# A change to a kernel

A Trainium2 kernel in raw Bass. Each change is traced through the code before it is run; then its result is given, and at the end why.

## The inputs

The reference program's inputs, by name, type and shape:

~~~text
dense_ctx: float32 [2048, 16]
ids: int32 [2048, 40]
tbl_0: float32 [1000, 32]
tbl_1: float32 [1250, 32]
tbl_2: float32 [1000, 32]
tbl_3: float32 [12500, 32]
tbl_4: float32 [1000, 32]
tbl_5: float32 [125000, 32]
tbl_6: float32 [12500, 32]
tbl_7: float32 [1000, 32]
tbl_8: float32 [1000, 32]
tbl_9: float32 [12500, 32]
tbl_10: float32 [12500, 32]
tbl_11: float32 [1000, 32]
tbl_12: float32 [125000, 32]
tbl_13: float32 [1000, 32]
tbl_14: float32 [125000, 32]
tbl_15: float32 [1250, 32]
tbl_16: float32 [125000, 32]
tbl_17: float32 [1250, 32]
tbl_18: float32 [1000, 32]
tbl_19: float32 [1250, 32]
tbl_20: float32 [1000, 32]
tbl_21: float32 [125000, 32]
tbl_22: float32 [125000, 32]
tbl_23: float32 [1000, 32]
tbl_24: float32 [12500, 32]
tbl_25: float32 [125000, 32]
tbl_26: float32 [1000, 32]
tbl_27: float32 [12500, 32]
tbl_28: float32 [1250, 32]
tbl_29: float32 [12500, 32]
tbl_30: float32 [1250, 32]
tbl_31: float32 [1000, 32]
tbl_32: float32 [1000, 32]
tbl_33: float32 [1000, 32]
tbl_34: float32 [1000, 32]
tbl_35: float32 [1250, 32]
tbl_36: float32 [1000, 32]
tbl_37: float32 [1250, 32]
tbl_38: float32 [1000, 32]
tbl_39: float32 [1250, 32]
W_top1: float32 [796, 512]
b_top1: float32 [512]
W_top2: float32 [512, 256]
b_top2: float32 [256]
W_top3: float32 [256, 1]
L0_rec_W: float32 [780, 32, 32]
~~~

## The kernel

This version passes the check below.

~~~python
from contextlib import ExitStack
import numpy as np
import concourse.bass as bass
from concourse import mybir
F32 = mybir.dt.float32
BF16 = mybir.dt.bfloat16
I32 = mybir.dt.int32
I16 = mybir.dt.int16
ACT = mybir.ActivationFunctionType
ALU = mybir.AluOpType
PART = 128
BATCH, FIELDS, EMB, DENSE = 2048, 40, 32, 16
HID1, HID2 = 512, 256
CHUNK = 512
CHUNKS = BATCH // CHUNK
Q = PART // EMB
GROUPS = FIELDS // Q
GATHERS = CHUNK // EMB
PAIRS = FIELDS * (FIELDS - 1) // 2
QUADS = GROUPS * (GROUPS + 1) // 2
TOTAL = CHUNKS * QUADS
PER_KT = EMB // Q
KT = -(-QUADS // PER_KT)
DENSE_ROW = Q * (PER_KT - 1)
M1, M2 = HID1 // PART, HID2 // PART
ROW_SLOTS, ET_SLOTS, PROD_SLOTS = 6, 13, 3
PAIR_BANKS = 3
TRANSPOSE_AHEAD = 2
SUMS_BEHIND = 2
LOADS = [(0, 3), (3, 10), (10, 21), (21, 36), (36, QUADS)]
SPLITS = [(0, 0), (1, 0), (0, 1), (1, 1), (2, 0), (2, 1)]
ROUNDS = [(0, 0), (1, 0), (0, 1), (1, 1), (2, 0), (2, 1)]
LAYERS = [(KT, M1), (M1, M2), (M2, 1)]
MLP_OUTS = M1 + M2 + 1
MLP_STEPS = [(layer_, m_, k_) for layer_, (ins_, outs_) in enumerate(LAYERS)
             for m_ in range(outs_) for k_ in range(ins_)]
def mlp_out(layer, m):
    return sum(outs for _, outs in LAYERS[:layer]) + m
HOT_ROWS = 1000
HOT_FIELDS = [0, 2, 4, 7, 8, 11, 13, 18, 20, 23, 26, 31]
PERM = HOT_FIELDS + [f for f in range(FIELDS) if f not in HOT_FIELDS]
HOT_GROUPS = len(HOT_FIELDS) // Q
HOT_COUNT = (3, 3, 2, 3)
HOTS = [(t, g) for t in range(CHUNKS) for g in range(HOT_COUNT[t])]
GATHERED = [(t, g) for t in range(CHUNKS) for g in range(HOT_COUNT[t], GROUPS)]
UNITS, PARTS_OF = 8, 3
HOT_SLOTS = 4
def quad(n):
    g = max(g for g in range(GROUPS) if g * (g + 1) // 2 <= n)
    return g, n - g * (g + 1) // 2
def quad_of(g, c):
    return g * (g + 1) // 2 + c
def plan_sides():
    sides = {(t, n): [] for t in range(CHUNKS) for n in range(QUADS)}
    for u in range(UNITS):
        sides[0, u // 3].append(("hot", 2, u))
    for t in range(CHUNKS):
        mlp = [("mlp",) + step for step in MLP_STEPS] if t > 0 else []
        ahead = [[("hot", h, u) for u in range(UNITS)] for h, (t_, _) in enumerate(HOTS) if t_ == t + 1]
        first = LAYERS[0][0] * LAYERS[0][1]
        work = mlp[:first] + sum(ahead[:1], []) + mlp[first:] + sum(ahead[1:], [])
        costs = [SIDE_COST[item[0]] for item in work]
        a, b = SIDE_QUADS[t > 0]
        done = 0
        for n in range(a, b, SIDE_STEP):
            share = sum(costs) * min(1.0, (n + SIDE_STEP - a) / (b - a))
            while done < len(work) and (sum(costs[:done + 1]) <= share + 1e-6 or n + SIDE_STEP >= b):
                sides[t, n].append(work[done])
                done += 1
        assert done == len(work)
    return sides
SIDE_COST = {"mlp": 0.9, "hot": 0.7}
SIDE_QUADS = [(12, 54), (3, 53)]
SIDE_STEP = 2
SIDES = plan_sides()
def use_of(t, item):
    return ("hot", item[1]) if item[0] == "hot" else ("mlp", t - 1, mlp_out(item[1], item[2]))
USES = [("hot", 0), ("hot", 1)]
for (t_, n_), items_ in sorted(SIDES.items()):
    for item_ in items_:
        if use_of(t_, item_) not in USES:
            USES.append(use_of(t_, item_))
USE_BEFORE = dict(zip(USES[1:], USES))
FIRST_UNIT = {item[1]: at for at, items in SIDES.items() for item in items if item[0] == "hot" and item[2] == 0}
SHORTENED_AT = {(t, max(0, n - 5)): h for h, (t, n) in FIRST_UNIT.items() if h > 2}
assert len(SHORTENED_AT) == len(HOTS) - 3
def wait(engine, semaphore, count):
    if count > 0:
        engine.wait_ge(semaphore, count)
def hots_until(t, g):
    return sum(h <= (t, g) for h in HOTS)
def gathered_until(t, g):
    return sum(h <= (t, g) for h in GATHERED)
def rows_of(g, c):
    return range(Q) if c < g else range(1, Q)
def first_of_sum(kt, r):
    return next(n for n in range(kt * PER_KT, QUADS) if r in rows_of(*quad(n)))
def last_of_sum(kt, r):
    return [n for n in range(kt * PER_KT, min((kt + 1) * PER_KT, QUADS)) if r in rows_of(*quad(n))][-1]
def build(nc, ids, bases, table, hot_ids, hot_table, dense, wt, w1, b1, w2, b2, w3, out):
    ctx = ExitStack()
    with ctx:
        def sb(name, shape, dt=F32):
            return ctx.enter_context(nc.sbuf_tensor(name, shape, dt))
        def sem(name):
            return ctx.enter_context(nc.semaphore(name))
        weights = sb("weights", [PART, QUADS, PART])
        rows = sb("rows", [PART, ROW_SLOTS, CHUNK])
        eT = sb("eT", [PART, ET_SLOTS, CHUNK])
        prods = sb("prods", [PART, PROD_SLOTS, Q, CHUNK])
        zs = sb("zs", [PART, 2, KT, CHUNK])
        h1s = sb("h1s", [PART, M1, CHUNK])
        h2s = sb("h2s", [PART, M2, CHUNK])
        y_row = sb("y_row", [1, CHUNK])
        w1s = sb("w1s", [PART, KT, HID1])
        w2s = sb("w2s", [PART, M1, HID2])
        w3s = sb("w3s", [PART, M2])
        b1s = sb("b1s", [PART, M1])
        b2s = sb("b2s", [PART, M2])
        idx = sb("idx", [PART, GROUPS, CHUNKS, GATHERS], I32)
        base = sb("base", [PART, GROUPS], I32)
        dense_s = sb("dense_s", [DENSE, CHUNK])
        ids32 = sb("ids32", [PART, Q, CHUNK], I32)
        ids16 = sb("ids16", [PART, 2, Q, CHUNK], I16)
        code = sb("code", [PART, UNITS], I32)
        hot = sb("hot", [PART, HOT_SLOTS, Q, CHUNK], BF16)
        parts = sb("parts", [PART, HOT_GROUPS, PARTS_OF, Q * UNITS * EMB], BF16)
        select = sb("select", [PART, EMB + DENSE_ROW])
        place = sb("place", [DENSE, Q, EMB])
        tps = ctx.enter_context(nc.psum_tensor("tps", [PART, PAIR_BANKS, 2, CHUNK], F32))
        zps = ctx.enter_context(nc.psum_tensor("zps", [PART, CHUNK], F32))
        mlp_ps = ctx.enter_context(nc.psum_tensor("mlp_ps", [PART, CHUNK], F32))
        spare = zs[:, :, :, :].rearrange("p a k c -> p (a k c)")
        group_cols = Q * UNITS * EMB
        raw_parts = [spare[:, g * group_cols:(g + 1) * group_cols] for g in range(HOT_GROUPS)]
        spare_ids = spare[:, HOT_GROUPS * group_cols:HOT_GROUPS * group_cols + Q * CHUNK].bitcast(I32)
        wide_ids = [spare_ids if h == 1 else ids32[:, :, :].rearrange("p q c -> p (q c)") for h in range(len(HOTS))]
        between_banks = [mlp_ps[:, :]] * MLP_OUTS
        last_banks = [mlp_ps[:, :]] + [tps[:, at // 2, at % 2, :] for at in range(MLP_OUTS - 1)]
        ids_loaded = sem("ids_loaded")
        ids_based = sem("ids_based")
        rows_gathered = [sem(f"rows_gathered{s}") for s in range(ROW_SLOTS)]
        w_loaded = [sem(f"w_loaded{s}") for s in range(len(LOADS))]
        hot_ids_loaded = [sem(f"hot_ids_loaded{s}") for s in range(2)]
        hot_table_loaded = [sem(f"hot_table_loaded{g}") for g in range(HOT_GROUPS)]
        ids_short = sem("ids_short")
        rounded = sem("rounded")
        remainder = sem("remainder")
        hot_made = sem("hot_made")
        hot_used = sem("hot_used")
        hot_drained = sem("hot_drained")
        code_built = sem("code_built")
        consts_built = sem("consts_built")
        place_built = sem("place_built")
        mlp_loaded = sem("mlp_loaded")
        dense_loaded = sem("dense_loaded")
        transposed = sem("transposed")
        t_filled = sem("t_filled")
        multiplied = sem("multiplied")
        reduced = sem("reduced")
        z_drained = sem("z_drained")
        mlp_filled = sem("mlp_filled")
        mlp_drained = sem("mlp_drained")
        y_stored = sem("y_stored")
        gather_order = list(dict.fromkeys(g for _, g in GATHERED))
        def based_at(g):
            return gather_order.index(g) + 1
        def slot_free(engine, k):
            if k >= ET_SLOTS:
                t, g = divmod(k - ET_SLOTS, GROUPS)
                engine.wait_ge(multiplied, 2 * (t * QUADS + quad_of(GROUPS - 1, g) + 1))
        def group_there(engine, t, g):
            if g < HOT_COUNT[t]:
                engine.wait_ge(hot_drained, hots_until(t, g))
            else:
                engine.wait_ge(transposed, gathered_until(t, g))
        block = ctx.enter_context(nc.Block())
        @block.sync
        def _(sp):
            def load_ids(h):
                t, g = HOTS[h]
                src = hot_ids[g, t].partition_broadcast(PART)
                sp.dma_start(wide_ids[h], src).then_inc(hot_ids_loaded[h % 2], 16)
            def load_dense(t):
                wait(sp, reduced, (t - 1) * QUADS + PER_KT * (KT - 1) + 1)
                sp.dma_start(dense_s[:, :], dense[:, t * CHUNK:(t + 1) * CHUNK]).then_inc(dense_loaded, 16)
            sp.dma_start(idx[:], ids).then_inc(ids_loaded, 16)
            sp.dma_start(base[:], bases).then_inc(ids_loaded, 16)
            load_ids(0)
            sp.dma_start(raw_parts[0], hot_table[:, 0]).then_inc(hot_table_loaded[0], 16)
            load_ids(1)
            for g in range(1, HOT_GROUPS):
                sp.dma_start(raw_parts[g], hot_table[:, g]).then_inc(hot_table_loaded[g], 16)
            for t in range(CHUNKS):
                load_dense(t)
                for h in range(2, len(HOTS)):
                    if max(0, HOTS[h][0] - 1) == t:
                        sp.wait_ge(ids_short, h if h > 2 else 1)
                        load_ids(h)
        @block.gpsimd
        def _(pool):
            pool.iota(code[:, :], pattern=[[1, UNITS]], base=0, channel_multiplier=UNITS).then_inc(code_built, 1)
            pool.memset(place[:, :, :], 0.0).then_inc(place_built, 1)
            pool.wait_ge(place_built, 1)
            pool.affine_select(out=place[:, :, DENSE_ROW:], in_=place[:, :, DENSE_ROW:], compare_op=ALU.not_equal,
                               fill=1.0, base=0, pattern=[[-Q, Q], [-1, Q]],
                               channel_multiplier=1).then_inc(place_built, 1)
            for k, (t, g) in enumerate(GATHERED):
                wait(pool, ids_based, based_at(g))
                wait(pool, transposed, k - ROW_SLOTS + 1)
                for m in range(GATHERS):
                    pool.indirect_dma_start(
                        rows[:, k % ROW_SLOTS, m * EMB:(m + 1) * EMB], None, table,
                        bass.IndirectOffsetOnAxis(ap=idx[:, g, t, m:m + 1], axis=0),
                    ).then_inc(rows_gathered[k % ROW_SLOTS], 16)
        @block.scalar
        def _(act):
            def split_at(g, part):
                return SPLITS.index((g, part)) + 1
            def drain_z(t, kt):
                act.wait_ge(reduced, t * QUADS + min((kt + 1) * PER_KT, QUADS))
                act.activation(zs[:, t % 2, kt, :], zps[:, :], ACT.Copy).then_inc(z_drained, 1)
            def drain_mlp(t, banks, layer, m):
                out_tile = mlp_out(layer, m)
                act.wait_ge(mlp_filled, t * MLP_OUTS + out_tile + 1)
                if layer < 2:
                    dst, bias = [(h1s, b1s), (h2s, b2s)][layer]
                    act.activation(dst[:, m, :], banks[out_tile], ACT.Relu,
                                   bias=bias[:, m:m + 1]).then_inc(mlp_drained, 1)
                else:
                    wait(act, y_stored, t * 16)
                    act.activation(y_row[:, :], banks[out_tile][0:1, :], ACT.Copy).then_inc(mlp_drained, 1)
                    act.wait_ge(mlp_drained, t * MLP_OUTS + MLP_OUTS)
                    act.dma_start(out[0:1, t * CHUNK:(t + 1) * CHUNK], y_row[:, :]).then_inc(y_stored, 16)
            def shorten(h):
                act.wait_ge(hot_ids_loaded[h % 2], 16 * (h // 2 + 1))
                wait(act, hot_made, (h - 1) * UNITS)
                act.activation(ids16[:, h % 2].rearrange("p q c -> p (q c)"), wide_ids[h],
                               ACT.Copy).then_inc(ids_short, 1)
            def round_part(g, part):
                if part == 0:
                    act.wait_ge(hot_table_loaded[g], 16)
                else:
                    act.wait_ge(remainder, split_at(g, part - 1))
                act.activation(parts[:, g, part, :], raw_parts[g], ACT.Copy).then_inc(rounded, 1)
            def drain_hot(h):
                t, g = HOTS[h]
                act.wait_ge(hot_used, (h + 1) * UNITS)
                slot_free(act, t * GROUPS + g)
                act.activation(eT[:, (t * GROUPS + g) % ET_SLOTS, :], mlp_ps[:, :], ACT.Copy).then_inc(hot_drained, 1)
            def load_weights(a, b):
                for (from_, to), loaded in list(zip(LOADS, w_loaded))[a:b]:
                    act.dma_start(weights[:, from_:to, :], wt[:, from_:to, :]).then_inc(loaded, 16)
            load_weights(0, 1)
            shorten(0)
            round_part(0, 0)
            load_weights(1, 2)
            shorten(1)
            round_part(1, 0)
            round_part(0, 1)
            load_weights(2, len(LOADS))
            round_part(1, 1)
            round_part(2, 0)
            round_part(2, 1)
            for dst, src in ((w1s, w1), (w2s, w2), (w3s, w3), (b1s, b1), (b2s, b2)):
                act.dma_start(dst[:], src).then_inc(mlp_loaded, 16)
            drain_hot(0)
            shorten(2)
            drain_hot(1)
            act.wait_ge(remainder, HOT_GROUPS * (PARTS_OF - 1))
            for at in range(TOTAL):
                t, n = divmod(at, QUADS)
                if (t, n) in SHORTENED_AT:
                    shorten(SHORTENED_AT[t, n])
                if at == QUADS:
                    act.wait_ge(mlp_loaded, 16 * 5)
                summed = at - SUMS_BEHIND
                if summed >= 0 and (summed % QUADS == QUADS - 1 or summed % QUADS % PER_KT == PER_KT - 1):
                    drain_z(summed // QUADS, summed % QUADS // PER_KT)
                for kind, *step in SIDES[t, n]:
                    if kind == "hot":
                        h, u = step
                        if u == UNITS - 1:
                            drain_hot(h)
                    else:
                        layer, m, k = step
                        if k == LAYERS[layer][0] - 1:
                            drain_mlp(t - 1, between_banks, layer, m)
            drain_z(CHUNKS - 1, KT - 1)
            for layer, (_, outs) in enumerate(LAYERS):
                for m in range(outs):
                    drain_mlp(CHUNKS - 1, last_banks, layer, m)
            act.wait_ge(y_stored, 16 * CHUNKS)
        @block.vector
        def _(dve):
            def rest(g, part):
                dve.wait_ge(rounded, ROUNDS.index((g, part)) + 1)
                if part == 1:
                    dve.wait_ge(remainder, SPLITS.index((g, 0)) + 1)
                dst = raw_parts[g] if part == 0 else parts[:, g, 2, :]
                dve.tensor_tensor(dst, raw_parts[g], parts[:, g, part, :], ALU.subtract).then_inc(remainder, 1)
            def make_unit(h, u):
                if u == 0:
                    dve.wait_ge(ids_short, h + 1)
                    if h == 0:
                        dve.wait_ge(code_built, 1)
                wait(dve, hot_used, h * UNITS + u - HOT_SLOTS + 1)
                dve.tensor_scalar(hot[:, (h * UNITS + u) % HOT_SLOTS], ids16[:, h % 2], code[:, u:u + 1], None,
                                  ALU.is_equal).then_inc(hot_made, 1)
            def make_units_of(at):
                for kind, *step in SIDES[divmod(at, QUADS)]:
                    if kind == "hot":
                        make_unit(*step)
            def transpose(k):
                t, g = GATHERED[k]
                dve.wait_ge(rows_gathered[k % ROW_SLOTS], (k // ROW_SLOTS + 1) * (16 * GATHERS))
                slot_free(dve, t * GROUPS + g)
                dve.transpose(eT[:, (t * GROUPS + g) % ET_SLOTS, :], rows[:, k % ROW_SLOTS, :]).then_inc(transposed, 1)
            dve.wait_ge(ids_loaded, 32)
            for g in gather_order:
                group = idx[:, g].rearrange("p t m -> p (t m)")
                dve.tensor_tensor(group, group, base[:, g:g + 1].to_broadcast([PART, CHUNKS * GATHERS]),
                                  ALU.add).then_inc(ids_based, 1)
            dve.memset(select[:, :], 0.0).then_inc(consts_built, 1)
            dve.wait_ge(consts_built, 1)
            for q in range(Q):
                dve.memset(select[EMB * q:EMB * (q + 1), DENSE_ROW + q:DENSE_ROW + q + 1],
                           1.0).then_inc(consts_built, 1)
            rest(0, 0)
            for u in range(2):
                make_unit(0, u)
            rest(1, 0)
            rest(0, 1)
            for u in range(2, UNITS):
                make_unit(0, u)
            rest(1, 1)
            for u in range(UNITS):
                make_unit(1, u)
                if u == 3:
                    rest(2, 0)
            rest(2, 1)
            make_units_of(0)
            done = 0
            for at in range(TOTAL):
                t, n = divmod(at, QUADS)
                g, c = quad(n)
                ahead = min(at + TRANSPOSE_AHEAD, TOTAL - 1)
                ahead = (ahead // QUADS, quad(ahead % QUADS)[0])
                while done < len(GATHERED) and GATHERED[done] <= ahead:
                    transpose(done)
                    done += 1
                if c == 0:
                    group_there(dve, t, g)
                wait(dve, reduced, at - PROD_SLOTS + 1)
                for half in range(2):
                    there = [r for r in rows_of(g, c) if r // 2 == half]
                    pair = (2 * at + half) % PAIR_BANKS
                    dve.wait_ge(t_filled, 2 * at + half + 1)
                    dve.tensor_tensor(prods[:, at % PROD_SLOTS, there[0]:there[-1] + 1, :],
                                      tps[:, pair, there[0] % 2:there[-1] % 2 + 1, :],
                                      eT[:, (t * GROUPS + c) % ET_SLOTS, :].unsqueeze(1).to_broadcast(
                                          [PART, len(there), CHUNK]),
                                      ALU.mult).then_inc(multiplied, 1)
                if at + 1 < TOTAL:
                    make_units_of(at + 1)
        @block.tensor
        def _(pe):
            def transform(at):
                t, n = divmod(at, QUADS)
                g, c = quad(n)
                if t == 0 and n in [a for a, _ in LOADS]:
                    pe.wait_ge(w_loaded[[a for a, _ in LOADS].index(n)], 16)
                if c == 0:
                    group_there(pe, t, g)
                wait(pe, multiplied, 2 * at - 1)
                for half in range(2):
                    for r in [r for r in rows_of(g, c) if r // 2 == half]:
                        part = slice(EMB * r, EMB * (r + 1))
                        last = pe.matmul(tps[:, (2 * at + half) % PAIR_BANKS, r % 2, :], weights[part, n, :],
                                         eT[part, (t * GROUPS + g) % ET_SLOTS, :], start=True, stop=True)
                    last.then_inc(t_filled, 1)
            def add_dense(t):
                pe.wait_ge(dense_loaded, 16 * (t + 1))
                if t == 0:
                    pe.wait_ge(place_built, 2)
                for r in range(Q):
                    pe.matmul(zps[EMB * r:EMB * (r + 1), :], place[:, r, :],
                              dense_s[:, :], start=True, stop=False)
            def reduce(at):
                t, n = divmod(at, QUADS)
                kt, slot = divmod(n, PER_KT)
                if slot == 0:
                    wait(pe, z_drained, t * KT + kt)
                    if kt == KT - 1:
                        add_dense(t)
                pe.wait_ge(multiplied, 2 * at + 2)
                for r in rows_of(*quad(n)):
                    off = DENSE_ROW - Q * slot
                    last = pe.matmul(zps[EMB * r:EMB * (r + 1), :], select[:, off:off + EMB],
                                     prods[:, at % PROD_SLOTS, r, :],
                                     start=kt < KT - 1 and n == first_of_sum(kt, r), stop=n == last_of_sum(kt, r))
                last.then_inc(reduced, 1)
            def bank_free(use):
                kind, *before = USE_BEFORE[use]
                if kind == "hot":
                    pe.wait_ge(hot_drained, before[0] + 1)
                else:
                    pe.wait_ge(mlp_drained, before[0] * MLP_OUTS + before[1] + 1)
            def look_up(h, u):
                t, g = HOTS[h]
                at = h * UNITS + u
                if u == 0 and h > 0:
                    bank_free(("hot", h))
                pe.wait_ge(hot_made, at + 1)
                for part in range(PARTS_OF):
                    if t == 0 and u == 0:
                        if part < 2:
                            pe.wait_ge(rounded, ROUNDS.index((g, part)) + 1)
                        else:
                            pe.wait_ge(remainder, SPLITS.index((g, 1)) + 1)
                    for q in range(Q):
                        col = (q * UNITS + u) * EMB
                        last = pe.matmul(mlp_ps[EMB * q:EMB * (q + 1), :], parts[:, g, part, col:col + EMB],
                                         hot[:, at % HOT_SLOTS, q, :], start=u == 0 and part == 0,
                                         stop=u == UNITS - 1 and part == PARTS_OF - 1)
                last.then_inc(hot_used, 1)
            def mlp(t, banks, layer, m, k):
                out_tile = mlp_out(layer, m)
                if k == 0 and banks is between_banks:
                    bank_free(("mlp", t, out_tile))
                if m == 0 and layer > 0:
                    pe.wait_ge(mlp_drained, t * MLP_OUTS + mlp_out(layer - 1, k) + 1)
                if layer == 0 and m == 0:
                    pe.wait_ge(z_drained, t * KT + k + 1)
                w = [w1s, w2s][layer][:, k, m * PART:(m + 1) * PART] if layer < 2 else w3s[:, k:k + 1]
                x = [zs[:, t % 2, k, :], h1s[:, k % M1, :], h2s[:, k % M2, :]][layer]
                dst = banks[out_tile] if layer < 2 else banks[out_tile][0:1, :]
                end = k == LAYERS[layer][0] - 1
                last = pe.matmul(dst, w, x, start=k == 0, stop=end)
                if end:
                    last.then_inc(mlp_filled, 1)
            for h in range(2):
                for u in range(UNITS):
                    look_up(h, u)
            pe.wait_ge(consts_built, 1 + Q)
            for at in range(TOTAL):
                t, n = divmod(at, QUADS)
                transform(at)
                if at >= SUMS_BEHIND:
                    reduce(at - SUMS_BEHIND)
                if at == QUADS:
                    pe.wait_ge(mlp_loaded, 16 * 5)
                for kind, *step in SIDES[t, n]:
                    if kind == "hot":
                        look_up(*step)
                    else:
                        mlp(t - 1, between_banks, *step)
            for at in range(TOTAL - SUMS_BEHIND, TOTAL):
                reduce(at)
            wait(pe, mlp_drained, (CHUNKS - 1) * MLP_OUTS)
            for layer, (ins, outs) in enumerate(LAYERS):
                for k in range(ins):
                    for m in range(outs):
                        mlp(CHUNKS - 1, last_banks, layer, m, k)
def kernel(**inputs):
    import concourse.bacc as bacc
    from concourse.bass_utils import run_bass_kernel_spmd
    x = {name: np.asarray(a) for name, a in inputs.items()}
    ids = x["ids"][:, PERM].reshape(CHUNKS, GATHERS, EMB, GROUPS, Q).transpose(4, 2, 3, 0, 1)
    ids = ids.reshape(PART, GROUPS, CHUNKS, GATHERS)
    tables = [x[f"tbl_{f}"] for f in range(FIELDS)]
    first = np.cumsum([0] + [len(a) for a in tables[:-1]], dtype=np.int32)
    bases = np.repeat(first[PERM].reshape(GROUPS, Q).T, EMB, axis=0)
    hot_ids = x["ids"][:, HOT_FIELDS].reshape(CHUNKS, CHUNK, HOT_GROUPS, Q).transpose(2, 0, 3, 1)
    hot_table = np.zeros((HOT_GROUPS, Q, PART * UNITS, EMB), tables[0].dtype)
    for at, f in enumerate(HOT_FIELDS):
        hot_table[at // Q, at % Q, :HOT_ROWS] = tables[f]
    hot_table = hot_table.reshape(HOT_GROUPS, Q, PART, UNITS * EMB).transpose(2, 0, 1, 3)
    number = {}
    for a in range(FIELDS):
        for b in range(a + 1, FIELDS):
            number[a, b] = len(number)
    w = x["L0_rec_W"]
    wt = np.zeros((Q, EMB, QUADS, Q, EMB), w.dtype)
    w1 = np.zeros((KT, PART, HID1), x["W_top1"].dtype)
    for n in range(QUADS):
        g, c = quad(n)
        for r in range(Q):
            for q in range(Q if c < g else r):
                a, b = PERM[c * Q + q], PERM[g * Q + r]
                k = number[min(a, b), max(a, b)]
                wt[r, :, n, q, :] = w[k].T if a < b else w[k]
                w1[n // PER_KT, EMB * r + Q * (n % PER_KT) + q] = x["W_top1"][k]
    for d in range(DENSE):
        w1[KT - 1, EMB * (d // Q) + DENSE_ROW + d % Q] = x["W_top1"][PAIRS + d]
    arrays = {
        "ids": ids,
        "bases": bases,
        "table": np.concatenate(tables),
        "hot_ids": hot_ids.reshape(HOT_GROUPS, CHUNKS, Q * CHUNK),
        "hot_table": hot_table.reshape(PART, HOT_GROUPS, Q * UNITS * EMB),
        "dense": x["dense_ctx"].T,
        "wt": wt.reshape(PART, QUADS, PART),
        "w1": w1.transpose(1, 0, 2),
        "b1": x["b_top1"].reshape(M1, PART).T,
        "w2": x["W_top2"].reshape(M1, PART, HID2).transpose(1, 0, 2),
        "b2": x["b_top2"].reshape(M2, PART).T,
        "w3": x["W_top3"].reshape(M2, PART).T,
    }
    arrays = {f"in_{name}": np.ascontiguousarray(a) for name, a in arrays.items()}
    nc = bacc.Bacc("TRN2", target_bir_lowering=False, num_devices=1)
    aps = {name: nc.dram_tensor(name, a.shape, mybir.dt.from_np(a.dtype), kind="ExternalInput").ap()
           for name, a in arrays.items()}
    out = nc.dram_tensor("out_y", (BATCH, 1), F32, kind="ExternalOutput").ap()
    build(nc, aps["in_ids"], aps["in_bases"], aps["in_table"], aps["in_hot_ids"],
          aps["in_hot_table"], aps["in_dense"], aps["in_wt"],
          aps["in_w1"], aps["in_b1"], aps["in_w2"], aps["in_b2"], aps["in_w3"], out.rearrange("b o -> o b"))
    r = run_bass_kernel_spmd(nc, [arrays], core_ids=[0])
    return r.results[0]["out_y"]
~~~

## The check

Each version is built for the chip and then run in the instruction-level simulator with its race detector on. The run must end, and the outputs must be finite and agree with the reference within bounds. A version can fail by a data race, a semaphore race, a deadlock, NaN or inf, wrong values, a read of memory that it has not written, or a refusal by the build. The simulator fills memory that was never written with NaN and refuses most reads of bytes that still belong to an earlier tile. The race detector takes semaphore waits and drains, with what follows from them, as order. Queue order serves between TensorE's matmuls and transposes, except in the row-tile case below; on another engine it does not order a compute instruction's write after an earlier compute instruction's read, whatever the distance. It also counts as data races, when nothing orders them, two engines on one PSUM bank and 32-partition quadrant, reads included; two matmuls from different row tiles of one tiling mode into one bank and quadrant; and two Pool instructions in which different Q7 cores both read or both write the same 16 partitions, the cores being counted from each operand's start partition. A wait on an engine's compute instruction covers its earlier compute instructions. Most reads of SBUF or PSUM bytes last written under another tensor's name are refused, padding included.

## Change 1, to the kernel above

~~~diff
--- before.py
+++ after.py
@@ -17,19 +17,52 @@
 GROUPS = FIELDS // Q
 GATHERS = CHUNK // EMB
 PAIRS = FIELDS * (FIELDS - 1) // 2
-QUADS = GROUPS * (GROUPS + 1) // 2
-TOTAL = CHUNKS * QUADS
 PER_KT = EMB // Q
-KT = -(-QUADS // PER_KT)
 DENSE_ROW = Q * (PER_KT - 1)
 M1, M2 = HID1 // PART, HID2 // PART
+def plan_quads():
+    def inside(g, rs):
+        others = [q for q in range(Q) if q not in rs]
+        return [(r, (g, g, tuple(sorted(rs[at + 1:] + others)))) for at, r in enumerate(rs)]
+    def packed(a, b, c, d):
+        a, b, c, d = inside(a, [0, 1, 2]), inside(b, [3, 0, 1]), inside(c, [2, 3, 0]), inside(d, [1, 2, 3])
+        return [dict(a + b[:1]), dict(b[1:] + c[:2]), dict(c[2:] + d)]
+    quads = []
+    for g in range(1, GROUPS):
+        quads += [{r: (g, c, tuple(range(Q))) for r in range(Q)} for c in range(g)]
+        if g == 1:
+            a, b = inside(0, [0, 1, 2]), inside(1, [2, 3, 0])
+            quads += [dict(a[:2] + b[:2]), dict(a[2:] + b[2:])]
+        elif (g - 1) % Q == 0:
+            quads += packed(*range(g - Q + 1, g + 1))
+    return quads
+QUAD = plan_quads()
+QUADS = len(QUAD)
+TOTAL = CHUNKS * QUADS
+KT = -(-QUADS // PER_KT)
+assert QUADS % PER_KT < PER_KT and sum(len(qs) for quad in QUAD for _, _, qs in quad.values()) == PAIRS
+def groups_of(n):
+    return {g for entry in QUAD[n].values() for g in entry[:2]}
+def first_quad(g):
+    return next(n for n in range(QUADS) if g in groups_of(n))
+def last_quad(g):
+    return [n for n in range(QUADS) if g in groups_of(n)][-1]
+def halves_of(n):
+    halves = []
+    for half in range(2):
+        there = [(r, QUAD[n][r][1]) for r in (2 * half, 2 * half + 1) if r in QUAD[n]]
+        if len(there) == 2 and there[0][1] == there[1][1]:
+            halves.append([(there[0][1], there[0][0], there[1][0])])
+        else:
+            halves.append([(c, r, r) for r, c in there])
+    assert all(halves)
+    return halves
 ROW_SLOTS, ET_SLOTS, PROD_SLOTS = 6, 13, 3
 PAIR_BANKS = 3
 TRANSPOSE_AHEAD = 2
-SUMS_BEHIND = 2
 LOADS = [(0, 3), (3, 10), (10, 21), (21, 36), (36, QUADS)]
-SPLITS = [(0, 0), (1, 0), (0, 1), (1, 1), (2, 0), (2, 1)]
-ROUNDS = [(0, 0), (1, 0), (0, 1), (1, 1), (2, 0), (2, 1)]
+SPLITS = [(0, 0), (0, 1), (1, 0), (1, 1), (2, 0), (2, 1)]
+ROUNDS = [(0, 0), (0, 1), (1, 0), (1, 1), (2, 0), (2, 1)]
 LAYERS = [(KT, M1), (M1, M2), (M2, 1)]
 MLP_OUTS = M1 + M2 + 1
 MLP_STEPS = [(layer_, m_, k_) for layer_, (ins_, outs_) in enumerate(LAYERS)
@@ -40,50 +73,53 @@
 HOT_FIELDS = [0, 2, 4, 7, 8, 11, 13, 18, 20, 23, 26, 31]
 PERM = HOT_FIELDS + [f for f in range(FIELDS) if f not in HOT_FIELDS]
 HOT_GROUPS = len(HOT_FIELDS) // Q
-HOT_COUNT = (3, 3, 2, 3)
+HOT_COUNT = (3, 3, 2, 2)
 HOTS = [(t, g) for t in range(CHUNKS) for g in range(HOT_COUNT[t])]
 GATHERED = [(t, g) for t in range(CHUNKS) for g in range(HOT_COUNT[t], GROUPS)]
 UNITS, PARTS_OF = 8, 3
 HOT_SLOTS = 4
-def quad(n):
-    g = max(g for g in range(GROUPS) if g * (g + 1) // 2 <= n)
-    return g, n - g * (g + 1) // 2
-def quad_of(g, c):
-    return g * (g + 1) // 2 + c
+def batches(steps):
+    tiles = {}
+    for step in steps:
+        tiles.setdefault(step[1:4], []).append(step)
+    cut = []
+    for tile in tiles.values():
+        starts = list(range(0, len(tile) - 1, 2))
+        cut += [tile[a:b] for a, b in zip(starts, starts[1:] + [len(tile)])]
+    return cut
 def plan_sides():
-    sides = {(t, n): [] for t in range(CHUNKS) for n in range(QUADS)}
+    sides = {at: [] for at in range(0, TOTAL, 2)}
     for u in range(UNITS):
-        sides[0, u // 3].append(("hot", 2, u))
+        if u >= HOT_SLOTS:
+            sides[0].append(("hot", 2, u))
     for t in range(CHUNKS):
-        mlp = [("mlp",) + step for step in MLP_STEPS] if t > 0 else []
-        ahead = [[("hot", h, u) for u in range(UNITS)] for h, (t_, _) in enumerate(HOTS) if t_ == t + 1]
+        mlp = [("mlp", t - 1) + step for step in MLP_STEPS] if t > 0 else []
+        ahead = [[[("hot", h, u)] for u in range(UNITS)] for h, (t_, _) in enumerate(HOTS) if t_ == t + 1]
         first = LAYERS[0][0] * LAYERS[0][1]
-        work = mlp[:first] + sum(ahead[:1], []) + mlp[first:] + sum(ahead[1:], [])
-        costs = [SIDE_COST[item[0]] for item in work]
-        a, b = SIDE_QUADS[t > 0]
+        work = batches(mlp[:first]) + sum(ahead[:1], []) + batches(mlp[first:]) + sum(ahead[1:], [])
+        costs = [sum(SIDE_COST[item[0]] for item in block) for block in work]
+        a, b = (t * QUADS + n for n in SIDE_QUADS[t > 0])
+        cycles = [at for at in sides if a <= at < b]
         done = 0
-        for n in range(a, b, SIDE_STEP):
-            share = sum(costs) * min(1.0, (n + SIDE_STEP - a) / (b - a))
-            while done < len(work) and (sum(costs[:done + 1]) <= share + 1e-6 or n + SIDE_STEP >= b):
-                sides[t, n].append(work[done])
+        for cycle, at in enumerate(cycles):
+            share = sum(costs) * (cycle + 1) / len(cycles)
+            while done < len(work) and sum(costs[:done]) + costs[done] / 2 <= share:
+                if sides[at] and work[done][0][0] == "mlp":
+                    break
+                sides[at] += work[done]
                 done += 1
         assert done == len(work)
     return sides
-SIDE_COST = {"mlp": 0.9, "hot": 0.7}
-SIDE_QUADS = [(12, 54), (3, 53)]
-SIDE_STEP = 2
+SIDE_COST = {"mlp": 0.9, "hot": 0.82}
+SIDE_QUADS = [(8, QUADS - 1), (3, QUADS - 1)]
 SIDES = plan_sides()
-def use_of(t, item):
-    return ("hot", item[1]) if item[0] == "hot" else ("mlp", t - 1, mlp_out(item[1], item[2]))
-USES = [("hot", 0), ("hot", 1)]
-for (t_, n_), items_ in sorted(SIDES.items()):
-    for item_ in items_:
-        if use_of(t_, item_) not in USES:
-            USES.append(use_of(t_, item_))
+def use_of(item):
+    return ("hot", item[1]) if item[0] == "hot" else ("mlp", item[1], mlp_out(item[2], item[3]))
+USES = list(dict.fromkeys([("hot", 0), ("hot", 1)] + [use_of(item) for at in SIDES for item in SIDES[at]]))
 USE_BEFORE = dict(zip(USES[1:], USES))
 FIRST_UNIT = {item[1]: at for at, items in SIDES.items() for item in items if item[0] == "hot" and item[2] == 0}
-SHORTENED_AT = {(t, max(0, n - 5)): h for h, (t, n) in FIRST_UNIT.items() if h > 2}
-assert len(SHORTENED_AT) == len(HOTS) - 3
+SHORTENED_AT = {at - 4: h for h, at in FIRST_UNIT.items() if h > 2}
+assert len(SHORTENED_AT) == len(HOTS) - 3 and min(SHORTENED_AT) >= 0
 def wait(engine, semaphore, count):
     if count > 0:
         engine.wait_ge(semaphore, count)
@@ -91,12 +127,10 @@
     return sum(h <= (t, g) for h in HOTS)
 def gathered_until(t, g):
     return sum(h <= (t, g) for h in GATHERED)
-def rows_of(g, c):
-    return range(Q) if c < g else range(1, Q)
 def first_of_sum(kt, r):
-    return next(n for n in range(kt * PER_KT, QUADS) if r in rows_of(*quad(n)))
+    return next(n for n in range(kt * PER_KT, QUADS) if r in QUAD[n])
 def last_of_sum(kt, r):
-    return [n for n in range(kt * PER_KT, min((kt + 1) * PER_KT, QUADS)) if r in rows_of(*quad(n))][-1]
+    return [n for n in range(kt * PER_KT, min((kt + 1) * PER_KT, QUADS)) if r in QUAD[n]][-1]
 def build(nc, ids, bases, table, hot_ids, hot_table, dense, wt, w1, b1, w2, b2, w3, out):
     ctx = ExitStack()
     with ctx:
@@ -168,12 +202,13 @@
         def slot_free(engine, k):
             if k >= ET_SLOTS:
                 t, g = divmod(k - ET_SLOTS, GROUPS)
-                engine.wait_ge(multiplied, 2 * (t * QUADS + quad_of(GROUPS - 1, g) + 1))
-        def group_there(engine, t, g):
-            if g < HOT_COUNT[t]:
-                engine.wait_ge(hot_drained, hots_until(t, g))
-            else:
-                engine.wait_ge(transposed, gathered_until(t, g))
+                engine.wait_ge(multiplied, 2 * (t * QUADS + last_quad(g) + 1))
+        def groups_there(engine, t, n):
+            for g in sorted(groups_of(n)):
+                if first_quad(g) == n and g < HOT_COUNT[t]:
+                    engine.wait_ge(hot_drained, hots_until(t, g))
+                elif first_quad(g) == n:
+                    engine.wait_ge(transposed, gathered_until(t, g))
         block = ctx.enter_context(nc.Block())
         @block.sync
         def _(sp):
@@ -184,19 +219,31 @@
             def load_dense(t):
                 wait(sp, reduced, (t - 1) * QUADS + PER_KT * (KT - 1) + 1)
                 sp.dma_start(dense_s[:, :], dense[:, t * CHUNK:(t + 1) * CHUNK]).then_inc(dense_loaded, 16)
+            def load_weights(a, b):
+                for (from_, to), loaded in list(zip(LOADS, w_loaded))[a:b]:
+                    sp.dma_start(weights[:, from_:to, :], wt[:, from_:to, :]).then_inc(loaded, 16)
+            def load_table(g):
+                sp.dma_start(raw_parts[g], hot_table[:, g]).then_inc(hot_table_loaded[g], 16)
             sp.dma_start(idx[:], ids).then_inc(ids_loaded, 16)
             sp.dma_start(base[:], bases).then_inc(ids_loaded, 16)
+            load_table(0)
             load_ids(0)
-            sp.dma_start(raw_parts[0], hot_table[:, 0]).then_inc(hot_table_loaded[0], 16)
+            load_table(1)
             load_ids(1)
-            for g in range(1, HOT_GROUPS):
-                sp.dma_start(raw_parts[g], hot_table[:, g]).then_inc(hot_table_loaded[g], 16)
+            load_weights(0, 1)
+            load_table(2)
+            load_weights(1, 2)
             for t in range(CHUNKS):
-                load_dense(t)
                 for h in range(2, len(HOTS)):
                     if max(0, HOTS[h][0] - 1) == t:
-                        sp.wait_ge(ids_short, h if h > 2 else 1)
+                        if h == 2:
+                            sp.wait_ge(hot_made, UNITS)
+                        else:
+                            sp.wait_ge(ids_short, h)
                         load_ids(h)
+                    if h == 2 and t == 0:
+                        load_weights(2, len(LOADS))
+                load_dense(t)
         @block.gpsimd
         def _(pool):
             pool.iota(code[:, :], pattern=[[1, UNITS]], base=0, channel_multiplier=UNITS).then_inc(code_built, 1)
@@ -248,44 +295,38 @@
                 act.wait_ge(hot_used, (h + 1) * UNITS)
                 slot_free(act, t * GROUPS + g)
                 act.activation(eT[:, (t * GROUPS + g) % ET_SLOTS, :], mlp_ps[:, :], ACT.Copy).then_inc(hot_drained, 1)
-            def load_weights(a, b):
-                for (from_, to), loaded in list(zip(LOADS, w_loaded))[a:b]:
-                    act.dma_start(weights[:, from_:to, :], wt[:, from_:to, :]).then_inc(loaded, 16)
-            load_weights(0, 1)
+            round_part(0, 0)
+            round_part(0, 1)
             shorten(0)
-            round_part(0, 0)
-            load_weights(1, 2)
+            round_part(1, 0)
             shorten(1)
-            round_part(1, 0)
-            round_part(0, 1)
-            load_weights(2, len(LOADS))
             round_part(1, 1)
-            round_part(2, 0)
-            round_part(2, 1)
             for dst, src in ((w1s, w1), (w2s, w2), (w3s, w3), (b1s, b1), (b2s, b2)):
                 act.dma_start(dst[:], src).then_inc(mlp_loaded, 16)
             drain_hot(0)
+            round_part(2, 0)
             shorten(2)
             drain_hot(1)
+            round_part(2, 1)
             act.wait_ge(remainder, HOT_GROUPS * (PARTS_OF - 1))
-            for at in range(TOTAL):
-                t, n = divmod(at, QUADS)
-                if (t, n) in SHORTENED_AT:
-                    shorten(SHORTENED_AT[t, n])
-                if at == QUADS:
+            for at in range(0, TOTAL, 2):
+                if at in SHORTENED_AT:
+                    shorten(SHORTENED_AT[at])
+                if at == QUADS // 2 * 2:
                     act.wait_ge(mlp_loaded, 16 * 5)
-                summed = at - SUMS_BEHIND
-                if summed >= 0 and (summed % QUADS == QUADS - 1 or summed % QUADS % PER_KT == PER_KT - 1):
-                    drain_z(summed // QUADS, summed % QUADS // PER_KT)
-                for kind, *step in SIDES[t, n]:
+                for kind, *step in SIDES[at]:
+                    if kind == "mlp":
+                        t, layer, m, k = step
+                        if k == LAYERS[layer][0] - 1:
+                            drain_mlp(t, between_banks, layer, m)
+                for summed in (at - 1, at):
+                    if summed >= 0 and (summed % QUADS == QUADS - 1 or summed % QUADS % PER_KT == PER_KT - 1):
+                        drain_z(summed // QUADS, summed % QUADS // PER_KT)
+                for kind, *step in SIDES[at]:
                     if kind == "hot":
                         h, u = step
                         if u == UNITS - 1:
                             drain_hot(h)
-                    else:
-                        layer, m, k = step
-                        if k == LAYERS[layer][0] - 1:
-                            drain_mlp(t - 1, between_banks, layer, m)
             drain_z(CHUNKS - 1, KT - 1)
             for layer, (_, outs) in enumerate(LAYERS):
                 for m in range(outs):
@@ -300,15 +341,17 @@
                 dst = raw_parts[g] if part == 0 else parts[:, g, 2, :]
                 dve.tensor_tensor(dst, raw_parts[g], parts[:, g, part, :], ALU.subtract).then_inc(remainder, 1)
             def make_unit(h, u):
-                if u == 0:
+                short = h > 0 or u >= 2
+                if h == 0 and u == 0:
+                    dve.wait_ge(hot_ids_loaded[0], 16)
+                    dve.wait_ge(code_built, 1)
+                elif u == (2 if h == 0 else 0):
                     dve.wait_ge(ids_short, h + 1)
-                    if h == 0:
-                        dve.wait_ge(code_built, 1)
                 wait(dve, hot_used, h * UNITS + u - HOT_SLOTS + 1)
-                dve.tensor_scalar(hot[:, (h * UNITS + u) % HOT_SLOTS], ids16[:, h % 2], code[:, u:u + 1], None,
-                                  ALU.is_equal).then_inc(hot_made, 1)
+                dve.tensor_scalar(hot[:, (h * UNITS + u) % HOT_SLOTS], ids16[:, h % 2] if short else ids32[:, :, :],
+                                  code[:, u:u + 1], None, ALU.is_equal).then_inc(hot_made, 1)
             def make_units_of(at):
-                for kind, *step in SIDES[divmod(at, QUADS)]:
+                for kind, *step in SIDES[at]:
                     if kind == "hot":
                         make_unit(*step)
             def transpose(k):
@@ -329,55 +372,57 @@
             rest(0, 0)
             for u in range(2):
                 make_unit(0, u)
-            rest(1, 0)
             rest(0, 1)
             for u in range(2, UNITS):
                 make_unit(0, u)
+                if u == 4:
+                    rest(1, 0)
             rest(1, 1)
             for u in range(UNITS):
                 make_unit(1, u)
-                if u == 3:
-                    rest(2, 0)
+            rest(2, 0)
             rest(2, 1)
-            make_units_of(0)
+            for u in range(HOT_SLOTS):
+                make_unit(2, u)
             done = 0
             for at in range(TOTAL):
                 t, n = divmod(at, QUADS)
-                g, c = quad(n)
                 ahead = min(at + TRANSPOSE_AHEAD, TOTAL - 1)
-                ahead = (ahead // QUADS, quad(ahead % QUADS)[0])
+                ahead = (ahead // QUADS, max(max(groups_of(n)) for n in range(ahead % QUADS + 1)))
                 while done < len(GATHERED) and GATHERED[done] <= ahead:
                     transpose(done)
                     done += 1
-                if c == 0:
-                    group_there(dve, t, g)
+                groups_there(dve, t, n)
                 wait(dve, reduced, at - PROD_SLOTS + 1)
-                for half in range(2):
-                    there = [r for r in rows_of(g, c) if r // 2 == half]
+                for half, banks in enumerate(halves_of(n)):
                     pair = (2 * at + half) % PAIR_BANKS
                     dve.wait_ge(t_filled, 2 * at + half + 1)
-                    dve.tensor_tensor(prods[:, at % PROD_SLOTS, there[0]:there[-1] + 1, :],
-                                      tps[:, pair, there[0] % 2:there[-1] % 2 + 1, :],
-                                      eT[:, (t * GROUPS + c) % ET_SLOTS, :].unsqueeze(1).to_broadcast(
-                                          [PART, len(there), CHUNK]),
-                                      ALU.mult).then_inc(multiplied, 1)
-                if at + 1 < TOTAL:
+                    for c, r, to in banks:
+                        last = dve.tensor_tensor(prods[:, at % PROD_SLOTS, r:to + 1, :],
+                                                 tps[:, pair, r % 2:to % 2 + 1, :],
+                                                 eT[:, (t * GROUPS + c) % ET_SLOTS, :].unsqueeze(1).to_broadcast(
+                                                     [PART, to - r + 1, CHUNK]),
+                                                 ALU.mult)
+                    last.then_inc(multiplied, 1)
+                if at == 0:
+                    make_units_of(0)
+                elif at % 2 == 1 and at + 1 < TOTAL:
                     make_units_of(at + 1)
         @block.tensor
         def _(pe):
             def transform(at):
                 t, n = divmod(at, QUADS)
-                g, c = quad(n)
                 if t == 0 and n in [a for a, _ in LOADS]:
                     pe.wait_ge(w_loaded[[a for a, _ in LOADS].index(n)], 16)
-                if c == 0:
-                    group_there(pe, t, g)
+                groups_there(pe, t, n)
                 wait(pe, multiplied, 2 * at - 1)
                 for half in range(2):
-                    for r in [r for r in rows_of(g, c) if r // 2 == half]:
-                        part = slice(EMB * r, EMB * (r + 1))
-                        last = pe.matmul(tps[:, (2 * at + half) % PAIR_BANKS, r % 2, :], weights[part, n, :],
-                                         eT[part, (t * GROUPS + g) % ET_SLOTS, :], start=True, stop=True)
+                    for r in (2 * half, 2 * half + 1):
+                        if r in QUAD[n]:
+                            part = slice(EMB * r, EMB * (r + 1))
+                            slot = (t * GROUPS + QUAD[n][r][0]) % ET_SLOTS
+                            last = pe.matmul(tps[:, (2 * at + half) % PAIR_BANKS, r % 2, :], weights[part, n, :],
+                                             eT[part, slot, :], start=True, stop=True)
                     last.then_inc(t_filled, 1)
             def add_dense(t):
                 pe.wait_ge(dense_loaded, 16 * (t + 1))
@@ -394,7 +439,7 @@
                     if kt == KT - 1:
                         add_dense(t)
                 pe.wait_ge(multiplied, 2 * at + 2)
-                for r in rows_of(*quad(n)):
+                for r in sorted(QUAD[n]):
                     off = DENSE_ROW - Q * slot
                     last = pe.matmul(zps[EMB * r:EMB * (r + 1), :], select[:, off:off + EMB],
                                      prods[:, at % PROD_SLOTS, r, :],
@@ -443,20 +488,26 @@
                 for u in range(UNITS):
                     look_up(h, u)
             pe.wait_ge(consts_built, 1 + Q)
-            for at in range(TOTAL):
-                t, n = divmod(at, QUADS)
+            for at in range(0, TOTAL, 2):
                 transform(at)
-                if at >= SUMS_BEHIND:
-                    reduce(at - SUMS_BEHIND)
-                if at == QUADS:
+                if at == 0:
+                    for u in range(HOT_SLOTS):
+                        look_up(2, u)
+                steps = [item for item in SIDES[at] if item[0] == "mlp"]
+                if at == QUADS // 2 * 2:
                     pe.wait_ge(mlp_loaded, 16 * 5)
-                for kind, *step in SIDES[t, n]:
+                for _, t, layer, m, k in steps:
+                    mlp(t, between_banks, layer, m, k)
+                if not steps and at > 0:
+                    reduce(at - 1)
+                transform(at + 1)
+                if steps:
+                    reduce(at - 1)
+                reduce(at)
+                for kind, *step in SIDES[at]:
                     if kind == "hot":
                         look_up(*step)
-                    else:
-                        mlp(t - 1, between_banks, *step)
-            for at in range(TOTAL - SUMS_BEHIND, TOTAL):
-                reduce(at)
+            reduce(TOTAL - 1)
             wait(pe, mlp_drained, (CHUNKS - 1) * MLP_OUTS)
             for layer, (ins, outs) in enumerate(LAYERS):
                 for k in range(ins):
@@ -484,9 +535,8 @@
     wt = np.zeros((Q, EMB, QUADS, Q, EMB), w.dtype)
     w1 = np.zeros((KT, PART, HID1), x["W_top1"].dtype)
     for n in range(QUADS):
-        g, c = quad(n)
-        for r in range(Q):
-            for q in range(Q if c < g else r):
+        for r, (g, c, qs) in QUAD[n].items():
+            for q in qs:
                 a, b = PERM[c * Q + q], PERM[g * Q + r]
                 k = number[min(a, b), max(a, b)]
                 wt[r, :, n, q, :] = w[k].T if a < b else w[k]
~~~

### Trace

1. The diff in order.
- Constants: `plan_quads` replaces the triangular numbering, touching `QUAD`, `QUADS`, `TOTAL`, `KT`, `halves_of`, `first_quad` and `last_quad`. `SPLITS` and `ROUNDS` are reordered.
- `HOT_COUNT` becomes (3,3,2,2). `SIDES` is keyed by even `at`, with `batches`, new `USES` and new `SHORTENED_AT`.
- `slot_free` and `groups_there`: waits on `multiplied`, `hot_drained`, `transposed`.
- sync: tables, ids and weights reordered; `load_dense(t)` moved behind the id loads; h=2 waits `hot_made`.
- scalar: start order, two-quad cycle, drains reordered.
- vector: units (0,0) and (0,1) read `ids32`; `rest` calls moved; four units of hot 2 come before the loop; a half may take two multiplies.
- tensor: cycles of two transforms with mlp and sums between, four early look-ups of hot 2.
- host: `wt` and `w1` filled from `QUAD`.

2. Quad count. Cross quads: 1+...+9 = 45. Extra: 2 at g=1, 3 at g=5, 3 at g=9, so QUADS = 53, TOTAL = 212 (even) and KT = 7. Pairs are 45·16 + 10·6 = 780 = 40·39/2, so the assert holds. `inside(c, [2,3,0])` gives 2:{0,1,3}, 3:{0,1}, 0:{1}, each pair once. The last kt uses slots 0..4, so dense columns 28..31 (slot 7) stay free.

3. Does the arithmetic survive? Output column is `DENSE_ROW + q - off` = 4·slot+q, and `w1[n // PER_KT, EMB * r + Q * (n % PER_KT) + q]` matches. Weight blocks outside `qs` are zero, and their `w1` rows too. Every kt starts with a quad holding all four r (0, 8, 16, 24, 32, 40, 48), so each quadrant gets its `start=True`; kt=6 gets it from `add_dense`. Quad 2 is {2: group 0, 0: group 1}: both halves are non-empty, and the sum reads only rows 0 and 2, which the multiply wrote. Closed.

4. PSUM pairs. Half index j = 2·at+half uses pair j%3, last used by j-3. `wait(pe, multiplied, 2 * at - 1)` covers halves 0..2at-2, and half 1 needs 2at-2. The multiplier waited `t_filled` first, so older matmuls from another row tile in that bank are also ordered. Within a half, r even and odd go to different banks. With a split half (quad 52: r0 with group 8, r1 with group 9) only the last multiply increments; a wait on it covers the earlier one. Closed.

5. eT slots. `last_quad`: groups 0..5 give 41..46, 6→50, 7→51, 8→52, 9→52. Transposing (t,g) with g≥3 waits on group g-3 of t-1; g=2 (t=2,3) waits on group 9 of t-2; all lie behind the current multiply. First quads: 0,0,3,5,8,12,20,26,33,41. (0,3) is transposed at at=3, and `transform(5)` runs in cycle 4. `groups_there` waits for both groups 0 and 1 at quad 0. The generator's `n` in `ahead` does not overwrite the outer `n`.

6. Start-up. Scalar rounds in order (0,0),(0,1),(1,0),(1,1),(2,0),(2,1); this equals `ROUNDS`, and the vector `rest` order equals `SPLITS`. `round_part(0,1)` waits `remainder`≥1, given by `rest(0,0)`. make(0,4) needs `hot_used`≥1, and look-up (0,0) needs `remainder`≥2 from `rest(0,1)`, issued before. `rest(1,0)` needs `rounded` 3, which waits for table 1 only. make(1,4) needs look-up (1,0), which needs `hot_drained` 1; scalar drains hot 0 after `round_part(1,1)`, whose `remainder`≥3 is already made. `rest(2,0)` needs `rounded` 5, after `drain_hot(0)`. `round_part(2,1)` follows `drain_hot(1)`, needing make(1,7), which is before `rest(2,0)`. No cycle.

7. Is `ids32` overwritten while read? `load_ids(2)` now follows `sp.wait_ge(hot_made, UNITS)`. Eight units include both direct readers; unit 2 waited `ids_short`≥1, so shorten(0) is also finished. The direct readers wait `hot_ids_loaded[0]`≥16, and load 2 increments that semaphore only after them. Both operand forms are [128,4,512] with values under 2^24, exact in the fp32 compare; the Trainium skill (VectorE: DVE Perf Modes) lets a [P,1] operand be read at its own dtype. Closed.

8. Side plan, t=0: 24 units over cycles 8..50 (22 cycles). h=3 starts at 8, h=4 at 22, h=5 at 38, the last unit in 50. Shortening falls at 4, 18, 34. t=1: 25 cycles 56..104, h=6 at 82, h=7 at 98, last in 104. t=2: 24 cycles 110..156; one mlp block collides (cycle 11) and slips one cycle. h=8 starts at 134 and h=9 at 150. t=3: 17 blocks over 25 cycles. `done == len(work)` holds each time. `SHORTENED_AT` has 7 keys: 4, 18, 34, 78, 94, 130, 146, equal to 10-3; h=2 has no unit 0 in the plan and is excluded anyway.

9. Can `load_dense` starve behind ids? Dense 0 follows load 5, which waits `ids_short` 5 (at=18), and is needed at reduce(48). Dense 1 follows load 7, waiting shorten(6) at 78, needed at reduce(101). Dense 2 follows load 9, waiting shorten(8) at 130, needed at 154. Dense 3 waits `reduced`≥155, needed at 207. Overwrite: `reduced`≥49 puts `add_dense(0)` behind. Closed.

10. Cycle order. Cycle 0: transform(0), look-ups (2,0..3), transform(1) waiting `multiplied` 1, reduce(0), look-ups (2,4..7). make(2,7) waits `hot_used` 20, supplied by look-up (2,3), before transform(1). In a middle cycle, vector makes the units of `at` before multiply `at`; at most three exist and their slots were freed by earlier cycles. Multiply at+1 waits `reduced`≥at-1, that is reduce(at-2), issued in the previous cycle, with either place of reduce(at-1). Scalar drains mlp first, then z, then hot: tensor issues mlp first and look-ups last. If reduce(at) opens a kt it needs the z drain of at-1, which precedes scalar's hot drain in that cycle.

11. `mlp_ps` sharing. An mlp block breaks off if the cycle already holds anything, so within a cycle the order is mlp then hot, as tensor issues it and as `USES` lists it. In cycle 134 the last layer-0 block precedes look-up (8,0), which waits `mlp_drained` for that tile. Layer 2 is one block, in a later cycle than layer 1's last. The next mlp after a hot waits `hot_drained`.

12. z drains and spare memory. Chunk ends 52, 105, 158 are met in cycles 52, 106, 158, and 211 after the loop; the mlps begin at 56, 110, 162. The first write over `raw_parts` follows `remainder`≥6. `spare_ids` was read by shorten(1) on scalar; the later scalar write to `zs` follows `reduced`, which chains back through `hot_made` and `ids_short` 2. The final mlp reuses `tps` after reduce(211) waited `multiplied` 424, covering every vector read. `zs` reuse two chunks later follows `mlp_filled` waits on scalar.

13. Weighing. No place led to a failure. The riskiest new access is the direct vector read of `ids32` against `load_ids(2)`, closed by `sp.wait_ge(hot_made, UNITS)`; next is the late `load_dense`, closed by shortening at 18, 78 and 130 ahead of sums 48, 101 and 154. The forecast is a pass; the remaining doubt is an overlooked interleaving in the longer cycles.

Verdict before the run: it passes the check (chance of passing: 90 in 100).

### Result

The version passed the check. It also gave the right result on a Trainium2 chip.

## Why change 1 passed

A near version deadlocked:

~~~text
DeadlockException: Deadlock detected!
simulate(): machine quiescent with 6 timeline(s) still parked — deadlock:
  Core 0: ACT waits for PE, PE waits for ACT.
  Core 0: ACT is stuck at I-1621 (Activation, kernel.py:296): hot_used (Sem122) is 20 and must be >= 24. PE I-3503 (Matmult, kernel.py:464) would add 1, but comes 18 instructions after I-3483, where PE is stuck; 59 more instructions would add to it.
  Core 0: PE is stuck at I-3483 (EventSemaphore, just before kernel.py:420): hot_drained (Sem123) is 2 and must be >= 3. ACT I-1621 (Activation, kernel.py:296) would add 1, but ACT is stuck at it; 7 more instructions would add to it.
[cut]
~~~

From that version to this one:

~~~diff
--- before.py
+++ after.py
@@ -91,5 +91,6 @@
     sides = {at: [] for at in range(0, TOTAL, 2)}
     for u in range(UNITS):
-        sides[u // (UNITS // 2) * 2].append(("hot", 2, u))
+        if u >= HOT_SLOTS:
+            sides[0].append(("hot", 2, u))
     for t in range(CHUNKS):
         mlp = [("mlp", t - 1) + step for step in MLP_STEPS] if t > 0 else []
@@ -382,5 +383,6 @@
             rest(2, 0)
             rest(2, 1)
-            make_units_of(0)
+            for u in range(HOT_SLOTS):
+                make_unit(2, u)
             done = 0
             for at in range(TOTAL):
@@ -403,5 +405,7 @@
                                                  ALU.mult)
                     last.then_inc(multiplied, 1)
-                if at % 2 == 1 and at + 1 < TOTAL:
+                if at == 0:
+                    make_units_of(0)
+                elif at % 2 == 1 and at + 1 < TOTAL:
                     make_units_of(at + 1)
         @block.tensor
@@ -487,4 +491,7 @@
             for at in range(0, TOTAL, 2):
                 transform(at)
+                if at == 0:
+                    for u in range(HOT_SLOTS):
+                        look_up(2, u)
                 steps = [item for item in SIDES[at] if item[0] == "mlp"]
                 if at == QUADS // 2 * 2:
~~~

A tight place is group 2 at the start. `plan_quads` puts it first in quad 3, so `transform(3)`, second in cycle 2, waits through `groups_there` for `hot_drained` ≥ 3. Scalar gives that only after `drain_hot(2)` sees `hot_used` ≥ 24, that is after look-up (2,7).

Tensor issues a cycle's planned look-ups last, after both transforms. The near version's plan put units 0..3 in cycle 0 and units 4..7 in cycle 2, behind `transform(3)`. Its message fits exactly: `hot_used` is 20 (16 plus four), PE is parked with `hot_drained` at 2, and the Matmult I-3503 that would add to `hot_used` comes after I-3483 on PE. I-3483 is the wait of `transform(3)`: the message puts it just before line 420 with a count of 3, by the diff's line numbers that line is the matmul of `transform`, and quads 0 to 2 ask only for groups 0 and 1.

Here `if u >= HOT_SLOTS:` with `sides[0].append(("hot", 2, u))` plans units 4..7 in cycle 0, and `look_up(2, u)` after `transform(0)` takes units 0..3. All eight precede `transform(2)`. Vector keeps step: four units before the loop, then `make_units_of(0)` after multiply 0. Unit 7 needs `hot_used` ≥ 20, supplied by look-up (2,3). The deciding rule is from the code and confirmed by the message: an engine parked on a wait never issues the later instruction that would feed it.

The trace in hindsight. The forecast was right. Step 10 came nearest: it placed look-ups (2,4..7) in cycle 0 and checked `hot_used` 20 for make(2,7). Step 5 listed first quad 3 for group 2, but no step set `transform(3)`'s wait for `hot_drained` 3 against look-up (2,7), the very cycle in which the near version hung. Likewise step 8 has the last unit of t=0 in cycle 50 without noting that `transform(56)`, the first to wait for group 2 of chunk 1, runs in cycle 56. The recount agrees: 53 quads, 780 pairs, hot starts at 8, 22, 38, 82, 98, 134, 150, and dense needs at 48, 101, 154, 207. The pass settles step 13's doubt about an overlooked interleaving, as far as the simulator models it and for the chip result reported.

To carry over. When work is regrouped into cycles whose side items are issued last, check for each side result that its last item is issued in an earlier cycle than the first transform, even the second of the pair, that waits for it.
